# A change to a kernel

A Trainium2 kernel in Tile. Each change is traced through the code before it is run; then its result is given, and at the end why.

## The inputs

From the reference program:

~~~python
kernel_name = 'mk_gnn_preln_d1_gnn_r16_673c24'
~~~

The reference program's inputs, by name, type and shape:

~~~text
x: float32 [1024, 512]
src: int32 [16384]
dst: int32 [16384]
L0_gnn_cond: float32 [16, 256, 512]
L0_gnn_bn_w: float32 [512]
L0_gnn_bn_b: float32 [512]
L0_gnn_gcn_in_w: float32 [512, 512]
L0_gnn_gcn_in_b: float32 [512]
L0_gnn_gcn_out_w: float32 [512, 512]
L0_gnn_gcn_out_b: float32 [512]
L0_gnn_Wq: float32 [4, 512, 512]
L0_gnn_Wk: float32 [4, 512, 512]
L0_gnn_Wv: float32 [4, 512, 512]
L0_gnn_Wo: float32 [4, 512, 512]
L0_gnn_ln2_w: float32 [4, 512]
L0_gnn_ln2_b: float32 [4, 512]
L0_gnn_ln3_w: float32 [4, 512]
L0_gnn_ln3_b: float32 [4, 512]
L0_gnn_geglu_w: float32 [4, 512, 4096]
L0_gnn_geglu_b: float32 [4, 4096]
L0_gnn_ffo_w: float32 [4, 2048, 512]
L0_gnn_ffo_b: float32 [4, 512]
~~~

## The kernel

This version passes the check below. Parts that the changes do not touch are left out, as marked.

~~~python
from contextlib import ExitStack
import concourse.bass as bass
import concourse.tile as tile
from concourse import mybir
from concourse.masks import make_identity
from concourse._compat import with_exitstack
F32 = mybir.dt.float32
F16 = mybir.dt.float16
BF16 = mybir.dt.bfloat16
I32 = mybir.dt.int32
AF = mybir.ActivationFunctionType
OP = mybir.AluOpType
AX = mybir.AxisListType
P = 128
EPS = 1e-5
RSQRT_SEED = float(0x5F3759DF)
@with_exitstack
def gnn_kernel(
    ctx: ExitStack,
    tc: tile.TileContext,
    x: bass.AP,
    src: bass.AP,
# ... lines 23 to 43 left out
):
    nc = tc.nc
    N, D = x.shape
    E = src.shape[0]
    BS, M, DC = cond.shape
    L = Wq.shape[0]
    DFF = ffo_w.shape[1]
    H = 8
    DH = D // H
    NB = N // P
    KC = D // P
    HP = H // 2
    ET = E // P
    NPG = N // BS
    NG = NB
    R = DFF // D
    MB = M // P
    assert (D, DC, DH, NPG) == (512, 512, 64, 64) and M == 256
    const = ctx.enter_context(tc.tile_pool(name="const", bufs=1))
    slots = ctx.enter_context(tc.tile_pool(name="slots", bufs=36))
    work = ctx.enter_context(tc.tile_pool(name="work", bufs=10))
    hpool = ctx.enter_context(tc.tile_pool(name="hpool", bufs=1))
    rows = ctx.enter_context(tc.tile_pool(name="rows", bufs=2))
    small = ctx.enter_context(tc.tile_pool(name="small", bufs=4))
    dram = ctx.enter_context(tc.tile_pool(name="dram", bufs=1, space=bass.MemoryType.DRAM))
    psum = ctx.enter_context(tc.tile_pool(name="psum", bufs=8, space=bass.MemoryType.PSUM))
    def bank(name):
        return psum.tile([P, 512], F32, tag="bank", name=name)
    def t512(name, dtype=F32):
        return work.tile([P, 512], dtype, tag="t512", name=name)
    def slot(name):
        return slots.tile([P, 2, 512], F32, tag="slot", name=name)
    def slots_of(n, name):
        return [slot(f"{name}_{i}") for i in range(n)]
    def load_w(w2d, name):
        w = slots_of(2, name)
        for i in range(2):
            nc.sync.dma_start(
                w[i], w2d[2 * i * P:2 * (i + 1) * P, :].rearrange("(k p) f -> p k f", p=P)
            )
        return w
    def load_row(vec, offset, name):
        t = rows.tile([P, D], F32, tag="row", name=name)
        nc.sync.dma_start(
            t, bass.AP(tensor=vec.tensor, offset=vec.offset + offset, ap=[[0, P], [1, D]])
        )
        return t
    def four(t):
        return t.rearrange("p (a b) -> p a b", a=4)
    def rsqrt(var, name, eps=0.0):
        k = var.shape[1]
        def t(n, dtype=F32):
            return small.tile([P, k], dtype, tag=f"rs_{n}{k}", name=f"{n}_{name}",
                              bufs=4 if k == 1 else 2)
        v = t("v")
        nc.vector.tensor_scalar(v, var, float(eps), None, OP.add)
        half = t("half", I32)
        nc.vector.tensor_scalar(half, v.bitcast(I32), 1, None, OP.logical_shift_right)
        y = t("y")
        nc.vector.tensor_scalar(y.bitcast(I32), half, -1.0, RSQRT_SEED, OP.mult, OP.add)
        for i in range(3):
            a = t("a")
            nc.vector.scalar_tensor_tensor(a, y, -0.5, v, OP.mult, OP.mult)
            b = t("b")
            nc.vector.tensor_tensor(b, a, y, OP.mult)
            y2 = t("y")
            nc.vector.scalar_tensor_tensor(y2, b, 1.5, y, OP.add, OP.mult)
            y = y2
        return y
    def moments(xts, name):
        n = len(xts)
        mv = small.tile([P, 2 * n], F32, tag=f"mv{n}", name=f"mv_{name}", bufs=2)
        for i, xt in enumerate(xts):
            st = small.tile([P, 6], F32, tag="st", name=f"st_{name}_{i}")
            nc.vector.bn_stats(st, xt)
            nc.vector.bn_aggr(mv[:, 2 * i:2 * i + 2], st)
        return mv, rsqrt(mv.rearrange("p (n c) -> p n c", c=2)[:, :, 1], name, EPS)
    def scaled(xts, mv, rstd, name):
        xns = []
        for i, xt in enumerate(xts):
            xn = t512(f"xn_{name}_{i}")
            nc.vector.tensor_scalar(xn, xt, mv[:, 2 * i:2 * i + 1], rstd[:, i:i + 1],
                                    OP.subtract, OP.mult)
            xns.append(xn)
        return xns
    def normalised(xts, name):
        return scaled(xts, *moments(xts, name), name)
    def transposed(t, name):
        pt = bank(f"tr_{name}")
        for k in range(4):
            nc.tensor.transpose(pt[:, k * P:(k + 1) * P], t[:, k * P:(k + 1) * P], ident)
        return pt
    ident = const.tile([P, P], F32, name="ident")
    make_identity(nc, ident)
    ones = const.tile([P, 1], F32, name="ones")
    nc.vector.memset(ones, 1.0)
    cols = const.tile([P, 4 * L * KC + 2 * KC], F32, name="cols")
    gcols = const.tile([P, L * 2 * DFF // P], F32, name="gcols")
    dinv = const.tile([P, NB], F32, name="dinv")
    c_dram = dram.tile([NB, P, N], F32, name="c_dram")
    LN2W, LN2B, LN3W, LN3B = (i * L * KC for i in range(4))
    BNW = 4 * L * KC
    BNB = BNW + KC
    hall = hpool.tile([P, NB, D], F32, name="hall")
    h = [hall[:, nb, :] for nb in range(NB)]
    cond_dram = dram.tile([NG, P, 7 * 512], F32, name="cond_dram")
    def sums_of_b(t, b11, b12, b21, b22, t1, t2, t4, t_last=None):
        t.tensor_tensor(t1, b12, b11, OP.subtract)
        t.tensor_tensor(b12, b22, b12, OP.subtract)
        t.tensor_tensor(t2, b22, t1, OP.subtract)
        (t_last or t).tensor_tensor(t4, b21, t2, OP.subtract)
    def sums_of_a(t, a11, a12, a21, a22, s1, s2, s4):
        t.tensor_tensor(s1, a21, a22, OP.add)
        t.tensor_tensor(a21, a11, a21, OP.subtract)
        t.tensor_tensor(s2, s1, a11, OP.subtract)
        t.tensor_tensor(s4, a12, s2, OP.subtract)
    def halves_of(t):
        return t.rearrange("p (a b) -> p a b", a=2)
    def cond_blocks(t):
        b = [halves_of(t[i][:, j, :]) for i in range(4) for j in range(2)]
        return [b[0], b[1], b[3], b[6], b[4], b[5], b[2]]
    def prepare_cond(g):
        t = slots_of(4, f"ct_0_{g}")
        tiles = raw_conds.pop(g)
        for i, ctile in enumerate(tiles):
            pt = transposed(ctile, f"cond_{g}_{i}")
            r0 = (i % MB) * P
            to = t[i // MB].rearrange("p a (b c) -> p a b c", b=2)[:, :, :, r0:r0 + P]
            of = pt.rearrange("p (a b c) -> p a b c", a=2, b=2)
            if i % 2:
                nc.vector.tensor_copy(to, of)
            else:
                nc.scalar.copy(to, of)
        b = [t[i][:, j, :] for i in range(4) for j in range(2)]
        sums_of_b(nc.gpsimd, b[0], b[2], b[1], b[3], b[4], b[5], b[6])
        unsaved.append((g, t))
        return cond_blocks(t)
    unsaved, raw_conds = [], {}
    def fetch_cond(g):
        if g < NG:
            raw_conds[g] = [t512(f"cond_{g}_{i}") for i in range(2 * MB)]
            for i, ctile in enumerate(raw_conds[g]):
                nc.sync.dma_start(
                    ctile, cond[2 * g + i // MB, (i % MB) * P:(i % MB + 1) * P, :]
                )
    def save_conds():
        while unsaved:
            g, t = unsaved.pop()
            for i in range(4):
                to = cond_dram[g][:, 1024 * i:min(1024 * (i + 1), 3584)]
                nc.sync.dma_start(to, t[i].rearrange("p a b -> p (a b)")[:, :to.shape[1]])
    def load_cond(l, g):
        t = slots_of(4, f"ct_{l}_{g}")
        for i in range(4):
            of = cond_dram[g][:, 1024 * i:min(1024 * (i + 1), 3584)]
            nc.sync.dma_start(t[i].rearrange("p a b -> p (a b)")[:, :of.shape[1]], of)
        return cond_blocks(t)
    def next_cond(l, g):
        if g < NG:
            conds[l, g] = load_cond(l, g) if l else prepare_cond(g)
    conds = {}
    graph = ExitStack()
    gp = graph.enter_context(tc.tile_pool(name="graph", bufs=1))
    edges_i = gp.tile([ET, 2, P], I32, name="edges_i")
    nc.sync.dma_start(edges_i[:, 0, :], src.rearrange("(t p) -> t p", p=P))
    nc.scalar.dma_start(edges_i[:, 1, :], dst.rearrange("(t p) -> t p", p=P))
    xs = slots_of(NB // 2, "x")
    xb = [xs[nb // 2][:, nb % 2, :] for nb in range(NB)]
    for nb in range(NB):
        (nc.scalar if nb % 2 else nc.sync).dma_start(xb[nb], x[nb * P:(nb + 1) * P, :])
    w_in = load_w(gcn_in_w, "w_in")
    ids_f = slot("ids_f").rearrange("p a b -> p (a b)")
    nc.gpsimd.iota(ids_f, pattern=[[1, N]], base=0, channel_multiplier=0,
                   allow_small_or_imprecise_dtypes=True)
    ids = gp.tile([P, N], F16, name="ids")
    tid = gp.tile([P, 1], I32, name="tid")
    nc.gpsimd.iota(tid, pattern=[[0, 1]], base=0, channel_multiplier=1)
    n_cols = cols.shape[1]
    prow = gp.tile([n_cols, P], F32, name="prow")
    at = 0
# ... lines 224 to 229 left out
    grow = gp.tile([P, P], F32, name="grow")
    nc.gpsimd.dma_start(grow, geglu_b.rearrange("l (c p) -> (l c) p", p=P))
    WIN = 48
    AHEAD = (WIN - N // ET) // 2
    first_of = [min(max(t * (N // ET) - AHEAD, 0), N - WIN) for t in range(ET)]
    edges_f = gp.tile([ET, 3, P], F32, name="edges_f")
    nc.vector.tensor_copy(edges_f[:, 2, :], edges_i[:, 1, :])
    first = gp.tile([P, 2], F32, name="first")
# ... lines 238 to 240 left out
    part_i = gp.tile([ET, 2, P], I32, name="part_i")
    nc.vector.tensor_scalar(part_i[:, 0, :], edges_i[:, 0, :], P - 1, None, OP.bitwise_and)
    nc.vector.tensor_scalar(part_i[:, 1, :], edges_i[:, 0, :], 7, None, OP.logical_shift_right)
    high = gp.tile([ET, P], F32, name="high")
# ... lines 245 to 249 left out
    ends = gp.tile([P, 2], F32, name="ends")
    nc.vector.tensor_reduce(ends[:, 0:1], edges_f[:, 2, :], AX.X, OP.min)
    nc.vector.tensor_reduce(ends[:, 1:2], edges_f[:, 2, :], AX.X, OP.max)
    outside = gp.tile([P, 2], F32, name="outside")
    nc.vector.tensor_tensor(outside[:, 0:1], ends[:, 0:1], first[:, 0:1], OP.is_lt)
    nc.vector.tensor_tensor(outside[:, 1:2], ends[:, 1:2], first[:, 1:2], OP.is_ge)
    pe = bank("edges")
    for i in range(2):
        nc.tensor.transpose(pe[:, i * P:(i + 1) * P], edges_f[:, i, :], ident)
    pout = bank("outside")
    nc.tensor.matmul(pout[:1, :2], ones, outside, start=True, stop=True)
    pc = bank("pc")
    nc.tensor.transpose(pc[:, :n_cols], prow, ident[:n_cols, :n_cols])
    pg = bank("pg")
    nc.tensor.transpose(pg[:, :P], grow, ident)
    edges_t = gp.tile([P, 2, ET], F32, name="edges_t")
    nc.scalar.copy(edges_t, pe[:, :2 * P].rearrange("p (a b) -> p a b", a=2))
    low_t, key_t = edges_t[:, 0, :], edges_t[:, 1, :]
    n_out = gp.tile([1, 2], F32, name="n_out")
    nc.vector.tensor_copy(n_out, pout[:1, :2])
    total_out = gp.tile([1, 1], I32, name="total_out")
    nc.vector.tensor_tensor(total_out, n_out[:, 0:1], n_out[:, 1:2], OP.add)
    nc.scalar.copy(cols, pc[:, :n_cols])
    nc.scalar.copy(gcols, pg[:, :P])
    nc.scalar.copy(ids, ids_f)
    unsorted = nc.values_load(total_out, min_val=0, max_val=2 * P)
    h0T = [slots_of(2, f"h0T{i}") for i in range(2)]
    for i in range(2):
        blocks = range(4 * i, 4 * i + 4)
        for nb, xn in zip(blocks, normalised([xb[nb] for nb in blocks], f"x{i}")):
            pt = transposed(xn, f"x{nb}")
            c0 = (nb % 4) * P
# ... lines 282 to 284 left out
    bmv = small.tile([P, KC, 2], F32, tag="bmv", name="bmv", bufs=1)
    bst = small.tile([P, KC, 2, 6], F32, tag="bst", name="bst", bufs=1)
# ... lines 287 to 291 left out
    bvar = small.tile([P, KC], F32, tag="bvar", name="bvar", bufs=1)
    nc.vector.tensor_copy(bvar, bmv[:, :, 1])
    brs = rsqrt(bvar, "bn", EPS)
    bscale, bmean, bshift = (small.tile([P, KC], F32, tag=f"{n}", name=f"{n}", bufs=1)
                             for n in ("bscale", "bmean", "bshift"))
    nc.vector.tensor_tensor(bscale, brs, cols[:, BNW:BNW + KC], OP.mult)
    nc.vector.tensor_tensor(bmean, bmv[:, :, 0], bscale, OP.mult)
    nc.vector.tensor_tensor(bshift, cols[:, BNB:BNB + KC], bmean, OP.subtract)
    for i in range(2):
        for k in range(KC):
            hk = h0T[i][k // 2][:, k % 2, :]
            if k % 2:
                nc.vector.tensor_scalar(hk, hk, bscale[:, k:k + 1], bshift[:, k:k + 1],
                                        OP.mult, OP.add)
            else:
                nc.scalar.activation(hk, hk, AF.Identity, bias=bshift[:, k:k + 1],
                                     scale=bscale[:, k:k + 1])
    def project_block(nb, hT, w, name, hs, scale=None):
        ph = bank(f"hw_{name}_{nb}")
        c0 = (nb % 4) * P
        for k in range(KC):
            nc.tensor.matmul(ph, hT[nb // 4][k // 2][:, k % 2, c0:c0 + P],
                             w[k // 2][:, k % 2, :], start=(k == 0), stop=(k == KC - 1))
        if scale is None:
            nc.scalar.copy(hs[nb], ph)
        else:
            nc.vector.tensor_scalar(hs[nb], ph, scale[:, nb:nb + 1], None, OP.mult)
    def rows_of(name):
        pairs = slots_of(NB // 2, name)
        return [pairs[nb // 2][:, nb % 2, :] for nb in range(NB)]
    C = slots_of(NB, "c")
    by_source = [c.rearrange("p a (s n) -> p (a s) n", n=P) for c in C]
    sums_t = slot("sums_t").rearrange("p a b -> p (a b)")
    def sum_sources(d):
        nc.vector.tensor_reduce(sums_t[:, d * P:(d + 1) * P],
                                by_source[d].rearrange("p s n -> p n s"), AX.X, OP.add)
    def low_hot(t, name):
        hot = gp.tile([P, P], BF16, tag="low", name=name, bufs=6)
        nc.vector.tensor_scalar(hot, ids[:, :P], low_t[:, t:t + 1], None, OP.is_equal)
        return hot
    def touched(t):
        f = first_of[t]
        return range(f // P, (f + WIN - 1) // P + 1)
    acc, counted = {}, {}
    def count(t):
        low = low_hot(t, f"lo_{t}")
        hot = gp.tile([P, NB, WIN], BF16, tag="hot", name=f"hot_{t}", bufs=6)
        nc.vector.tensor_scalar(hot.rearrange("p s n -> p (s n)"), ids[:, :NB * WIN],
                                key_t[:, t:t + 1], None, OP.is_equal)
        for d in touched(t):
            begun = d in acc
            if not begun:
                acc[d] = [bank(f"cs_{d}_{i}") for i in range(2)]
            done = t + 1 == ET or d not in touched(t + 1)
            n0, n1 = max(first_of[t], d * P), min(first_of[t] + WIN, (d + 1) * P)
            for i in range(2):
                nc.tensor.matmul(
                    acc[d][i].rearrange("p (s n) -> p s n", n=P)[:, :, n0 - d * P:n1 - d * P],
                    low, hot[:, 4 * i:4 * i + 4, n0 - first_of[t]:n1 - first_of[t]],
                    start=not begun, stop=done, skip_group_check=True)
                if done:
                    nc.scalar.copy(C[d][:, i, :], acc[d][i])
            if done:
                counted[d] = t
        for d, when in list(counted.items()):
            if t - when >= 10 or t + 1 == ET:
                sum_sources(d)
                del counted[d]
    def count_any():
        pe = bank("edges_any")
        for i, of in enumerate((edges_f[:, 2, :], high)):
            nc.tensor.transpose(pe[:, i * P:(i + 1) * P], of, ident)
        both = slot("both")[:, :, :ET]
        nc.vector.tensor_copy(both, pe[:, :2 * P].rearrange("p (a b) -> p a b", a=2))
        masks = slot("masks").rearrange("p a (s t) -> p (a s) t", t=ET)
        for s in range(NB):
            nc.vector.tensor_scalar(masks[:, s, :], both[:, 1, :], float(s), None, OP.is_equal)
        for half in range(2):
            of = [bank(f"ca_{half}_{s}") for s in range(NB)]
            for t in range(ET):
                low = low_hot(t, f"la_{half}_{t}")
                for s in range(NB):
                    hot = gp.tile([P, 512], BF16, tag="hot", name=f"ha_{half}_{t}_{s}", bufs=6)
                    nc.vector.tensor_scalar(hot, ids[:, half * 512:(half + 1) * 512],
                                            both[:, 0, t:t + 1], masks[:, s, t:t + 1],
                                            OP.is_equal, OP.mult)
                    nc.tensor.matmul(of[s], low, hot, start=(t == 0), stop=(t == ET - 1))
            for s in range(NB):
                for q in range(4):
                    nc.scalar.copy(by_source[half * 4 + q][:, s, :], of[s][:, q * P:(q + 1) * P])
        for d in range(NB):
            sum_sources(d)
    raw_wk, raw_wv = load_w(Wk[0], "wk_0"), load_w(Wv[0], "wv_0")
    fetch_cond(0)
    fetch_cond(1)
    hs_in = rows_of("hs_in")
    for nb in range(NB):
        project_block(nb, h0T, w_in, "in", hs_in)
        for t in range(nb * ET // NB, (nb + 1) * ET // NB):
            count(t)
        if nb == NB // 2:
            next_cond(0, 0)
    with tc.If(unsorted > 0):
        count_any()
    pdeg = bank("deg")
    for d in range(NB):
        nc.tensor.matmul(pdeg[:, d:d + 1], sums_t[:, d * P:(d + 1) * P], ones,
                         start=True, stop=True, skip_group_check=True)
    deg = small.tile([P, NB], F32, tag="deg", name="deg", bufs=1)
    nc.vector.tensor_scalar(deg, pdeg[:, :NB], 1.0, None, OP.add)
    nc.vector.tensor_copy(dinv, rsqrt(deg, "deg"))
    for d in range(NB):
        nc.sync.dma_start(c_dram[d], C[d].rearrange("p a b -> p (a b)"))
    def aggregate(hs, name, emit):
        for d in range(NB):
            pa = bank(f"agg_{name}_{d}")
            for s in range(NB):
                nc.tensor.matmul(pa, by_source[d][:, s, :], hs[s],
                                 start=(s == 0), stop=(s == NB - 1))
            emit(d, pa, hs[d])
    bias_in = load_row(gcn_in_b, 0, "bias_in")
    def into_h(d, pa, own):
        nc.vector.tensor_tensor(h[d], pa, own, OP.add)
        nc.vector.scalar_tensor_tensor(h[d], h[d], dinv[:, d:d + 1], bias_in, OP.mult, OP.add)
    for nb in range(NB):
        own = hs_in[nb]
        if nb % 2:
            nc.vector.tensor_scalar(own, own, dinv[:, nb:nb + 1], None, OP.mult)
        else:
            nc.scalar.mul(own, own, dinv[:, nb:nb + 1])
    def acc_tile(name):
        return accs.tile([P, 512], F32, tag="acc", name=name)
    def norm(blocks, name):
        return dict(zip(blocks, normalised([h[nb] for nb in blocks], name)))
    def turn(xn, to_halves, c0, wcol, bcol, name, by=(0, 1)):
        pt = transposed(xn, name)
        for k in range(KC):
            to = to_halves[k // 2][:, k % 2, c0:c0 + P]
            of = pt[:, k * P:(k + 1) * P]
            w, b = cols[:, wcol + k:wcol + k + 1], cols[:, bcol + k:bcol + k + 1]
            if by[k % 2]:
                nc.vector.tensor_scalar(to, of, w, b, OP.mult, OP.add)
            else:
                nc.scalar.activation(to, of, AF.Identity, bias=b, scale=w)
    def blocks_of_w(w):
        return [w[k][:, :, d * M:(d + 1) * M] for d in range(2) for k in range(2)]
    def weight_sums(w, name):
        s = slots_of(2, name)
        blk = blocks_of_w(w)
        s1, s2, s4 = (halves_of(s[i // 2][:, i % 2, :]) for i in range(3))
        sums_of_a(nc.gpsimd, *blk, s1, s2, s4)
        return [blk[0], blk[1], s4, blk[3], s1, s2, blk[2]]
    def multiply(to, left, right, cols_of, start):
        for n, (l0, l1, r0, r1) in enumerate(cols_of):
            at = to if len(cols_of) == 1 else to[:, n * (r1 - r0):(n + 1) * (r1 - r0)]
            for k in range(2):
                nc.tensor.matmul(at, left[:, k, l0:l1], right[:, k, r0:r1],
                                 start=start and n == 0 and k == 0,
                                 stop=n == len(cols_of) - 1 and k == 1, skip_group_check=True)
    def seven(name, product, c11, c12, c21, c22, s1=None):
        b, c, d = (bank(f"{n}_{name}") for n in ("pb", "pc", "pd"))
        begun = s1 is not None
        if not begun:
            a = bank(f"pa_{name}")
            product(0, a, True)
            s1 = acc_tile(f"s1_{name}")
            nc.scalar.copy(s1, a)
        product(5, b, True)
        u2 = acc_tile(f"u2_{name}")
        nc.vector.tensor_tensor(u2, b, s1, OP.add)
        product(6, c, True)
        u3 = acc_tile(f"u3_{name}")
        nc.vector.tensor_tensor(u3, c, u2, OP.add)
        product(4, d, True)
        nc.vector.tensor_tensor(c22, halves_of(d), halves_of(u3), OP.add)
        if not begun:
            product(1, a, False)
            nc.scalar.copy(c11, halves_of(a))
        product(3, c, False)
        nc.vector.tensor_tensor(c21, halves_of(c), halves_of(u2), OP.add)
        product(2, d, False)
        nc.vector.tensor_tensor(c12, halves_of(d), halves_of(u2), OP.add)
    def blocks_out(t):
        return [t[d][:, :, b * M:(b + 1) * M] for d in range(2) for b in range(2)]
    def of_k(w, right):
        return lambda i, to, start: multiply(
            to, w[i], right[i], [(c * P, (c + 1) * P, 0, M) for c in range(2)], start)
    def of_v(w, right):
        return lambda i, to, start: multiply(
            to, right[i], w[i], [(c * P, (c + 1) * P, 0, M) for c in range(2)], start)
    def kv(l, g, wk, wv, between=lambda: None, begun=None):
        right = conds.pop((l, g))
        if begun is None:
            kT, v, s1 = slots_of(2, f"kT_{l}_{g}"), slots_of(2, f"v_{l}_{g}"), (None, None)
        else:
            kT, v, s1 = begun
        k11, k12, k21, k22 = blocks_out(kT)
        v11, v21, v12, v22 = blocks_out(v)
        seven(f"k_{l}_{g}", of_k(wk, right), k11, k12, k21, k22, s1[0])
        between()
        seven(f"v_{l}_{g}", of_v(wv, right), v11, v12, v21, v22, s1[1])
        return kT, v
    def begin_kv(l, g, wk, wv):
        right = conds[l, g]
        kT, v = slots_of(2, f"kT_{l}_{g}"), slots_of(2, f"v_{l}_{g}")
        firsts = slot(f"s1_{l}_{g}")
        s1 = [firsts[:, i, :] for i in range(2)]
        a = [bank(f"pa_{x}_{l}_{g}") for x in "kv"]
        of = [of_k(blocks_of_w(wk), right), of_v(blocks_of_w(wv), right)]
        for i in range(2):
            of[i](0, a[i], True)
            nc.scalar.copy(s1[i], a[i])
        for i in range(2):
            of[i](1, a[i], False)
            nc.scalar.copy(blocks_out((kT, v)[i])[0], halves_of(a[i]))
        return kT, v, s1
    def scores(l, g, qT, kT):
        c0 = (g % 4) * P
        probs = []
        banks = [bank(f"sc_{l}_{g}_{u}") for u in range(4)]
        for c2 in range(2):
            for a in range(2):
                for j in range(2):
                    pj = slice(j * DH, (j + 1) * DH)
                    for b in range(2):
                        nc.tensor.matmul(
                            banks[2 * c2 + j][b * NPG:(b + 1) * NPG, a * M:(a + 1) * M],
                            qT[g // 4][c2][pj, a, c0 + b * NPG:c0 + (b + 1) * NPG],
                            kT[c2][pj, a, b * M:(b + 1) * M], start=True, stop=True)
        for u in range(4):
            ps3 = banks[u].rearrange("p (a m) -> p a m", a=2)
            nmax = small.tile([P, 2], F32, tag="nmax", name=f"nmax_{l}_{g}_{u}")
            nc.vector.tensor_reduce(nmax, ps3, AX.X, OP.max, negate=True)
            pr = t512(f"pr_{l}_{g}_{u}")
            pr3 = pr.rearrange("p (a m) -> p a m", a=2)
            tot = small.tile([P, 2], F32, tag="tot", name=f"tot_{l}_{g}_{u}")
            for a in range(2):
                nc.scalar.activation(pr3[:, a, :], ps3[:, a, :], AF.Exp,
                                     bias=nmax[:, a:a + 1], accum_out=tot[:, a:a + 1])
            inv = small.tile([P, 2], F32, tag="inv", name=f"inv_{l}_{g}_{u}")
            nc.vector.reciprocal(inv, tot)
            for a in range(2):
                nc.vector.tensor_scalar(pr3[:, a, :], pr3[:, a, :], inv[:, a:a + 1], None, OP.mult)
            probs.append(pr)
        return probs
    def mix(l, g, probs, v, between=lambda: None):
        oT = t512(f"oT_{l}_{g}")
        po = bank(f"po_{l}_{g}")
# ... lines 540 to 552 left out
        last = None
# ... lines 554 to 571 left out
    def attn_out(l, g, oT, wo):
        pw = bank(f"pw_{l}_{g}")
        for c in range(HP):
            nc.tensor.matmul(pw, oT[:, c * P:(c + 1) * P], wo[c // 2][:, c % 2, :],
                             start=(c == 0), stop=(c == HP - 1))
        nc.vector.tensor_tensor(h[g], pw, h[g], OP.add)
    def order7(blk, s1, s2, s4):
        return [blk[0], blk[1], s4, blk[3], s1, s2, blk[2]]
    def load_geglu(l, r):
        return [load_w(geglu_w[l][:, r * D:(r + 1) * D], f"wval_{l}_{r}"),
                load_w(geglu_w[l][:, DFF + r * D:DFF + (r + 1) * D], f"wgate_{l}_{r}")]
    def load_out(l, r):
        return load_w(ffo_w[l][r * D:(r + 1) * D, :], f"wff_{l}_{r}")
    def geglu_weights(l, r, wval, wgate):
        s = slots_of(3, f"ges_{l}_{r}")
        sums_of_a(nc.gpsimd, *wval, *wgate, *s)
        return order7([*wval, *wgate], *s)
    def out_weights(t, l, r, wff):
        s = slots_of(2, f"wffs_{l}_{r}")
        b11, b12, b21, b22 = (wff[k][:, :, d * M:(d + 1) * M] for k in range(2) for d in range(2))
        t1, t2, t4 = (halves_of(s[i // 2][:, i % 2, :]) for i in range(3))
        sums_of_b(t, b11, b12, b21, b22, t1, t2, t4)
        return [b11, b21, b22, t4, t1, t2, b12]
    class Quad:
        def __init__(self, l, r, c, left, right, fT):
            self.n, self.c, self.fT = f"{l}_{r}_{c}", c, fT
            self.cv = l * 2 * DFF // P + r * KC + c
            self.left, self.right = left, right
        def product(self, i, to, start):
            multiply(to, self.left[i], self.right[i],
                     [(self.c * P, (self.c + 1) * P, 0, 512)], start)
        def first(self):
            self.a = bank(f"ga_{self.n}")
            self.product(0, self.a, True)
            self.s1 = acc_tile(f"gs1_{self.n}")
            nc.scalar.copy(self.s1, self.a)
        def second(self):
            self.product(1, self.a, False)
        def gate(self, pre, name):
            cg = self.cv + DFF // P
            nc.scalar.activation(pre, pre, AF.Gelu, bias=gcols[:, cg:cg + 1])
        def rest(self):
# ... lines 614 to 634 left out
            return lambda: nc.vector.scalar_tensor_tensor(f0, self.a, bias, g0, OP.add, OP.mult)
    def quads_of(l, r, left, right):
        fT = [slots_of(2, f"fT_{l}_{r}_{i}") for i in range(2)]
        return fT, slots_of(3, f"fs_{l}_{r}"), [Quad(l, r, c, left, right, fT) for c in range(KC)]
    def geglu(quads, fT, s, begun, beside=lambda c: None):
        for c, q in enumerate(quads):
            if not begun:
# ... lines 642 to 656 left out
        return order7([*fT[0], *fT[1]], *s)
    def ffn_out(l, r, s, left, right, last):
        n = f"{l}_{r}_{s}"
        t = nc.vector if last else nc.gpsimd
        a, b, c, d = (bank(f"{x}_{n}") for x in ("fa", "fb", "fc", "fd"))
        h11, h12, h21, h22 = (hall[:, 4 * i + 2 * s:4 * i + 2 * s + 2, j * M:(j + 1) * M]
                              for i in range(2) for j in range(2))
        def product(i, to, start):
            multiply(to, left[i], right[i],
                     [((2 * s + q) * P, (2 * s + q + 1) * P, 0, M) for q in range(2)], start)
        product(0, a, True)
        s1 = acc_tile(f"fs1_{n}")
        nc.scalar.copy(s1, a)
        product(6, c, True)
        s7 = acc_tile(f"fs7_{n}")
        nc.scalar.copy(s7, c)
        product(4, d, True)
        nc.vector.tensor_tensor(h22, halves_of(d), h22, OP.add)
        product(5, b, True)
        u2 = acc_tile(f"fu2_{n}")
        nc.vector.tensor_tensor(u2, b, s1, OP.add)
        t.tensor_tensor(h21, halves_of(u2), h21, OP.add)
        t.tensor_tensor(h12, halves_of(u2), h12, OP.add)
        t.tensor_tensor(s7, s7, u2, OP.add)
        t.tensor_tensor(h22, halves_of(s7), h22, OP.add)
        product(1, a, False)
        nc.vector.tensor_tensor(h11, halves_of(a), h11, OP.add)
        product(3, c, False)
        nc.vector.tensor_tensor(h21, halves_of(c), h21, OP.add)
        product(2, d, False)
        nc.vector.tensor_tensor(h12, halves_of(d), h12, OP.add)
    xns = {}
    def into_h_and_norm(d, pa, own):
        into_h(d, pa, own)
        xns.update(norm([d], f"ln2_0_{d}"))
        if d == 1:
            next_cond(0, 1)
        if d >= 2:
            turn_first(0, [d - 2])
    def turn_first(l, blocks):
        for nb in blocks:
            xn, c0 = xns.pop(nb), nb % 4 * P
            if l < L:
                turn(xn, lnT[nb // 4], c0, LN2W + l * KC, LN2B + l * KC, f"ln2_{l}_{nb}")
            else:
                pt = transposed(xn, f"hT_{nb}")
                for k in range(2):
                    nc.scalar.copy(lnT[nb // 4][k][:, :, c0:c0 + P],
                                   four(pt)[:, 2 * k:2 * k + 2, :])
    lnT = [slots_of(2, f"ln2T_0_{i}") for i in range(2)]
    begun = begin_kv(0, 0, raw_wk, raw_wv)
    aggregate(hs_in, "in", into_h_and_norm)
    graph.close()
    accs = ctx.enter_context(tc.tile_pool(name="accs", bufs=6))
    def load_rest(l):
        return (load_w(Wq[l], f"wq_{l}"), load_w(Wo[l], f"wo_{l}"),
                load_row(ffo_b, l * D, f"ffb_{l}"))
    def load_projections(l):
        wk, wv = load_w(Wk[l], f"wk_{l}"), load_w(Wv[l], f"wv_{l}")
        wk, wv = weight_sums(wk, f"wks_{l}"), weight_sums(wv, f"wvs_{l}")
        next_cond(l, 0)
        return (wk, wv, *load_rest(l))
    def load_last():
        w = load_w(gcn_out_w, "w_out")
        bias = load_row(gcn_out_b, 0, "bias_out")
        again = slots_of(NB, "ce")
        for d in range(NB):
            by_source[d] = again[d].rearrange("p a (s n) -> p (a s) n", n=P)
            nc.sync.dma_start(again[d].rearrange("p a b -> p (a b)"), c_dram[d])
        return w, bias
    projections = (weight_sums(raw_wk, "wks_0"), weight_sums(raw_wv, "wvs_0"), *load_rest(0))
    left_to_turn = [NB - 2, NB - 1]
    for l in range(L):
        wk, wv, wq, wo, ffb = projections
        kv_next = kv(l, 0, wk, wv, begun=begun)
        begun = None
        turn_first(l, left_to_turn)
        if l:
            next_cond(l, 1)
        qT = []
        for i in range(2):
            qt = slots_of(2, f"qT_{l}_{i}")
            for c in range(HP):
                pq = bank(f"pq_{l}_{i}_{c}")
                for k in range(KC):
                    nc.tensor.matmul(pq, wq[k // 2][:, k % 2, c * P:(c + 1) * P],
                                     lnT[i][k // 2][:, k % 2, :],
                                     start=(k == 0), stop=(k == KC - 1))
# ... lines 745 to 748 left out
        right = [ln3T[0][0], ln3T[0][1], ln3T[1][1], ln3S[2], ln3S[0], ln3S[1], ln3T[1][0]]
        def ln3_norm(nb):
            ln3_scale(nb, moments([h[nb]], f"ln3_{l}_{nb}"))
        def ln3_scale(nb, of):
            xns[nb], = scaled([h[nb]], *of, f"ln3_{l}_{nb}")
            nc.gpsimd.tensor_tensor(h[nb], h[nb], ffb, OP.add)
        def ln3_turn(nb, by=(0, 1)):
            turn(xns.pop(nb), ln3T[nb // 4], nb % 4 * P, LN3W + l * KC, LN3B + l * KC,
                 f"ln3_{l}_{nb}", by)
        def ln3_sums(t, nb):
            c0 = nb % 4 * P
            of = [ln3T[i][k][:, :, c0:c0 + P] for k in range(2) for i in range(2)]
            sums_of_b(t, *of, *(x[:, :, c0:c0 + P] for x in ln3S), nc.gpsimd)
# ... lines 762 to 785 left out
        kT, v = kv_next
# ... lines 787 to 802 left out
        ln3_sums(nc.vector, g)
        last = l == L - 1
        lnT = None
        base, fetched = [], {}
        def fetch_x(nb):
            fetched[nb] = t512(f"x_again_{nb}")
            nc.sync.dma_start(fetched[nb], x[nb * P:(nb + 1) * P, :])
        def base_of(nb):
            if not base:
                base.extend(rows_of("base"))
                fetch_x(0)
            if nb + 1 < NB:
                fetch_x(nb + 1)
            xt = fetched.pop(nb)
            xn, = normalised([xt], f"again_{nb}")
            nc.vector.scalar_tensor_tensor(base[nb], xn, 0.0, xt, OP.max, OP.add)
        def after_set(which):
            if last:
                xns.update({nb: h[nb] for nb in which})
            else:
                for i in range(0, len(which), 2):
                    xns.update(norm(which[i:i + 2], f"ln2_{l + 1}_{which[i]}"))
        for r in range(R):
            if r:
                wff = out_weights(nc.gpsimd, l, r, raw_out)
            else:
                raw_out = load_out(l, 0)
            if r + 1 < R:
                raw = load_geglu(l, r + 1)
            if r:
                fT, fS, quads = quads_of(l, r, left, right)
                beside = lambda c: None
                if last and r >= R - 2:
                    beside = lambda c: base_of(4 * (r - R + 2) + c)
            else:
                wff = []
                beside = lambda c: wff.extend(
                    out_weights(nc.vector, l, 0, raw_out) if c == 2 else [])
            fT = geglu(quads, fT, fS, not r, beside)
            if r + 1 < R:
                raw_out = load_out(l, r + 1)
                left = geglu_weights(l, r + 1, *raw)
                for s in range(2):
                    ffn_out(l, r, s, fT, wff, False)
            else:
                lnT = [slots_of(2, f"ln2T_{l + 1}_{i}") for i in range(2)]
                if last:
                    w_out, bias_out = load_last()
                else:
                    projections = load_projections(l + 1)
                ffn_out(l, r, 0, fT, wff, True)
                after_set([0, 1, 4, 5])
                ffn_out(l, r, 1, fT, wff, True)
                turn_first(l + 1, [0, 1, 4, 5])
                left_to_turn = [2, 3, 6, 7]
                after_set(left_to_turn)
    turn_first(L, left_to_turn)
    def into_out(d, pa, own):
        nc.gpsimd.tensor_tensor(base[d], base[d], bias_out, OP.add)
        ot = t512(f"ot_{d}")
        nc.vector.tensor_tensor(ot, pa, own, OP.add)
        nc.vector.scalar_tensor_tensor(ot, ot, dinv[:, d:d + 1], base[d], OP.mult, OP.add)
        nc.sync.dma_start(out[d * P:(d + 1) * P, :], ot)
    hs_out = rows_of("hs_out")
    for nb in range(NB):
        project_block(nb, lnT, w_out, "out", hs_out, dinv)
    aggregate(hs_out, "out", into_out)
_INS = [
# ... lines 871 to 876 left out
def kernel(**inputs):
# ... lines 878 to 883 left out
    arrays, args = {}, []
    for name in _INS:
        a = _np.ascontiguousarray(inputs[name])
        arrays[f"in_{name}_dram"] = a
        args.append(
            nc.dram_tensor(
# ... lines 890 to 893 left out
    args.append(
        nc.dram_tensor("out_0_dram", shape, _mybir.dt.float32, kind="ExternalOutput").ap()
# ... lines 896 to 901 left out
~~~

## The check

Each version is built for the chip and then run in the instruction-level simulator with its race detector on. The run must end, and the outputs must be finite and agree with the reference within bounds. A version can fail by a data race, a semaphore race, a deadlock, NaN or inf, wrong values, a read of memory that it has not written, or a refusal by the build. The simulator fills memory that was never written with NaN and refuses most reads of bytes that still belong to an earlier tile. Tile gives a tile its slot at its first write; tiles of one tag take their slots in the order in which the code first writes them, while other ready work may be reordered; a deadlock over slots is found when the kernel is built. The race detector takes semaphore waits and drains, with what follows from them, as order. Queue order serves between TensorE's matmuls and transposes, except in the row-tile case below; on another engine it does not order a compute instruction's write after an earlier compute instruction's read, whatever the distance. It also counts as data races, when nothing orders them, two engines on one PSUM bank and 32-partition quadrant, reads included; two matmuls from different row tiles of one tiling mode into one bank and quadrant; and two Pool instructions in which different Q7 cores both read or both write the same 16 partitions, the cores being counted from each operand's start partition. A wait on an engine's compute instruction covers its earlier compute instructions. Most reads of SBUF or PSUM bytes last written under another tensor's name are refused, padding included.

## Change 1, to the kernel above

~~~diff
--- before.py
+++ after.py
@@ -202,6 +202,37 @@
         if g < NG:
             conds[l, g] = load_cond(l, g) if l else prepare_cond(g)
     conds = {}
+    def blocks_of_w(w):
+        return [w[k][:, :, d * M:(d + 1) * M] for d in range(2) for k in range(2)]
+    def multiply(to, left, right, cols_of, start):
+        for n, (l0, l1, r0, r1) in enumerate(cols_of):
+            at = to if len(cols_of) == 1 else to[:, n * (r1 - r0):(n + 1) * (r1 - r0)]
+            for k in range(2):
+                nc.tensor.matmul(at, left[:, k, l0:l1], right[:, k, r0:r1],
+                                 start=start and n == 0 and k == 0,
+                                 stop=n == len(cols_of) - 1 and k == 1, skip_group_check=True)
+    def blocks_out(t):
+        return [t[d][:, :, b * M:(b + 1) * M] for d in range(2) for b in range(2)]
+    def of_k(w, right):
+        return lambda i, to, start: multiply(
+            to, w[i], right[i], [(c * P, (c + 1) * P, 0, M) for c in range(2)], start)
+    def of_v(w, right):
+        return lambda i, to, start: multiply(
+            to, right[i], w[i], [(c * P, (c + 1) * P, 0, M) for c in range(2)], start)
+    def begin_kv(l, g, wk, wv):
+        right = conds[l, g]
+        kT, v = slots_of(2, f"kT_{l}_{g}"), slots_of(2, f"v_{l}_{g}")
+        firsts = slot(f"s1_{l}_{g}")
+        s1 = [firsts[:, i, :] for i in range(2)]
+        a = [bank(f"pa_{x}_{l}_{g}") for x in "kv"]
+        of = [of_k(blocks_of_w(wk), right), of_v(blocks_of_w(wv), right)]
+        for i in range(2):
+            of[i](0, a[i], True)
+            nc.scalar.copy(s1[i], a[i])
+        for i in range(2):
+            of[i](1, a[i], False)
+            nc.scalar.copy(blocks_out((kT, v)[i])[0], halves_of(a[i]))
+        return kT, v, s1
     graph = ExitStack()
     gp = graph.enter_context(tc.tile_pool(name="graph", bufs=1))
     edges_i = gp.tile([ET, 2, P], I32, name="edges_i")
@@ -265,6 +296,8 @@
     edges_t = gp.tile([P, 2, ET], F32, name="edges_t")
     nc.scalar.copy(edges_t, pe[:, :2 * P].rearrange("p (a b) -> p a b", a=2))
     low_t, key_t = edges_t[:, 0, :], edges_t[:, 1, :]
+    minus_low = gp.tile([P, ET], F32, name="minus_low")
+    nc.scalar.mul(minus_low, pe[:, :P], -1.0)
     n_out = gp.tile([1, 2], F32, name="n_out")
     nc.vector.tensor_copy(n_out, pout[:1, :2])
     total_out = gp.tile([1, 1], I32, name="total_out")
@@ -306,56 +339,72 @@
             else:
                 nc.scalar.activation(hk, hk, AF.Identity, bias=bshift[:, k:k + 1],
                                      scale=bscale[:, k:k + 1])
-    def project_block(nb, hT, w, name, hs, scale=None):
+    def project_steps(nb, hT, w, name, hs, scale=None):
         ph = bank(f"hw_{name}_{nb}")
         c0 = (nb % 4) * P
         for k in range(KC):
             nc.tensor.matmul(ph, hT[nb // 4][k // 2][:, k % 2, c0:c0 + P],
-                             w[k // 2][:, k % 2, :], start=(k == 0), stop=(k == KC - 1))
+                             w[k // 2][:, k % 2, :], start=(k == 0), stop=(k == KC - 1),
+                             skip_group_check=True)
+            yield
         if scale is None:
             nc.scalar.copy(hs[nb], ph)
         else:
             nc.vector.tensor_scalar(hs[nb], ph, scale[:, nb:nb + 1], None, OP.mult)
+    def project_block(*args):
+        for _ in project_steps(*args):
+            pass
     def rows_of(name):
         pairs = slots_of(NB // 2, name)
         return [pairs[nb // 2][:, nb % 2, :] for nb in range(NB)]
     C = slots_of(NB, "c")
     by_source = [c.rearrange("p a (s n) -> p (a s) n", n=P) for c in C]
     sums_t = slot("sums_t").rearrange("p a b -> p (a b)")
-    def sum_sources(d):
+    pdeg = bank("deg")
+    def degrees(d):
         nc.vector.tensor_reduce(sums_t[:, d * P:(d + 1) * P],
                                 by_source[d].rearrange("p s n -> p n s"), AX.X, OP.add)
+        nc.tensor.matmul(pdeg[:, d:d + 1], sums_t[:, d * P:(d + 1) * P], ones,
+                         start=True, stop=True, skip_group_check=True)
     def low_hot(t, name):
         hot = gp.tile([P, P], BF16, tag="low", name=name, bufs=6)
         nc.vector.tensor_scalar(hot, ids[:, :P], low_t[:, t:t + 1], None, OP.is_equal)
         return hot
+    def low_hots(t, n):
+        off = gp.tile([P, n, P], BF16, tag="off", name=f"off_{t}", bufs=2)
+        for i in range(n):
+            nc.scalar.activation(off[:, i, :], ids[:, :P], AF.Abs, bias=minus_low[:, t + i:t + i + 1])
+        nc.scalar.activation(off, off, AF.Relu, bias=1.0, scale=-1.0)
+        return [off[:, i, :] for i in range(n)]
+    HALF = P // 2
+    acc, counted, lows = {}, {}, {}
     def touched(t):
         f = first_of[t]
-        return range(f // P, (f + WIN - 1) // P + 1)
-    acc, counted = {}, {}
+        return range(f // HALF, (f + WIN - 1) // HALF + 1)
     def count(t):
-        low = low_hot(t, f"lo_{t}")
-        hot = gp.tile([P, NB, WIN], BF16, tag="hot", name=f"hot_{t}", bufs=6)
+        if t % 8 == 0:
+            lows.update(zip(range(t + 4, t + 8), low_hots(t + 4, 4)))
+        low = lows.pop(t) if t in lows else low_hot(t, f"lo_{t}")
+        hot = gp.tile([P, NB, WIN], BF16, tag="hot", name=f"hot_{t}", bufs=10)
         nc.vector.tensor_scalar(hot.rearrange("p s n -> p (s n)"), ids[:, :NB * WIN],
                                 key_t[:, t:t + 1], None, OP.is_equal)
-        for d in touched(t):
-            begun = d in acc
+        for j in touched(t):
+            begun = j in acc
             if not begun:
-                acc[d] = [bank(f"cs_{d}_{i}") for i in range(2)]
-            done = t + 1 == ET or d not in touched(t + 1)
-            n0, n1 = max(first_of[t], d * P), min(first_of[t] + WIN, (d + 1) * P)
-            for i in range(2):
-                nc.tensor.matmul(
-                    acc[d][i].rearrange("p (s n) -> p s n", n=P)[:, :, n0 - d * P:n1 - d * P],
-                    low, hot[:, 4 * i:4 * i + 4, n0 - first_of[t]:n1 - first_of[t]],
-                    start=not begun, stop=done, skip_group_check=True)
-                if done:
-                    nc.scalar.copy(C[d][:, i, :], acc[d][i])
+                acc[j] = bank(f"cs_{j}")
+            done = t + 1 == ET or j not in touched(t + 1)
+            n0, n1 = max(first_of[t], j * HALF), min(first_of[t] + WIN, (j + 1) * HALF)
+            to = acc[j].rearrange("p (s n) -> p s n", n=HALF)
+            nc.tensor.matmul(to[:, :, n0 - j * HALF:n1 - j * HALF],
+                             low, hot[:, :, n0 - first_of[t]:n1 - first_of[t]],
+                             start=not begun, stop=done, skip_group_check=True)
             if done:
-                counted[d] = t
+                nc.scalar.copy(by_source[j // 2][:, :, j % 2 * HALF:(j % 2 + 1) * HALF], to)
+                if j % 2:
+                    counted[j // 2] = t
         for d, when in list(counted.items()):
-            if t - when >= 10 or t + 1 == ET:
-                sum_sources(d)
+            if t - when >= 8:
+                degrees(d)
                 del counted[d]
     def count_any():
         pe = bank("edges_any")
@@ -366,42 +415,51 @@
         masks = slot("masks").rearrange("p a (s t) -> p (a s) t", t=ET)
         for s in range(NB):
             nc.vector.tensor_scalar(masks[:, s, :], both[:, 1, :], float(s), None, OP.is_equal)
-        for half in range(2):
-            of = [bank(f"ca_{half}_{s}") for s in range(NB)]
+        for quarter in range(4):
+            of = [bank(f"ca_{quarter}_{s}") for s in range(4)]
+            n0 = quarter * 2 * P
             for t in range(ET):
-                low = low_hot(t, f"la_{half}_{t}")
-                for s in range(NB):
-                    hot = gp.tile([P, 512], BF16, tag="hot", name=f"ha_{half}_{t}_{s}", bufs=6)
-                    nc.vector.tensor_scalar(hot, ids[:, half * 512:(half + 1) * 512],
-                                            both[:, 0, t:t + 1], masks[:, s, t:t + 1],
-                                            OP.is_equal, OP.mult)
-                    nc.tensor.matmul(of[s], low, hot, start=(t == 0), stop=(t == ET - 1))
-            for s in range(NB):
-                for q in range(4):
-                    nc.scalar.copy(by_source[half * 4 + q][:, s, :], of[s][:, q * P:(q + 1) * P])
+                low = low_hot(t, f"la_{quarter}_{t}")
+                for s in range(4):
+                    hot = t512(f"ha_{quarter}_{t}_{s}", BF16).rearrange("p (a n) -> p a n", a=2)
+                    for i in range(2):
+                        nc.vector.tensor_scalar(hot[:, i, :], ids[:, n0:n0 + 2 * P],
+                                                both[:, 0, t:t + 1],
+                                                masks[:, 2 * s + i, t:t + 1],
+                                                OP.is_equal, OP.mult)
+                    nc.tensor.matmul(of[s], low, hot.rearrange("p a n -> p (a n)"),
+                                     start=(t == 0), stop=(t == ET - 1))
+            for s in range(4):
+                for i in range(2):
+                    for q in range(2):
+                        nc.scalar.copy(by_source[2 * quarter + q][:, 2 * s + i, :],
+                                       of[s][:, (2 * i + q) * P:(2 * i + q + 1) * P])
         for d in range(NB):
-            sum_sources(d)
+            degrees(d)
     raw_wk, raw_wv = load_w(Wk[0], "wk_0"), load_w(Wv[0], "wv_0")
     fetch_cond(0)
     fetch_cond(1)
     hs_in = rows_of("hs_in")
-    for nb in range(NB):
-        project_block(nb, h0T, w_in, "in", hs_in)
-        for t in range(nb * ET // NB, (nb + 1) * ET // NB):
-            count(t)
-        if nb == NB // 2:
+    steps = (step for nb in range(NB) for step in project_steps(nb, h0T, w_in, "in", hs_in))
+    for t in range(ET):
+        if t % (ET // (NB * KC)) == 0:
+            next(steps)
+        count(t)
+        if t == ET // 2:
             next_cond(0, 0)
+    for _ in steps:
+        pass
+    begun = begin_kv(0, 0, raw_wk, raw_wv)
+    for d in counted:
+        degrees(d)
     with tc.If(unsorted > 0):
         count_any()
-    pdeg = bank("deg")
-    for d in range(NB):
-        nc.tensor.matmul(pdeg[:, d:d + 1], sums_t[:, d * P:(d + 1) * P], ones,
-                         start=True, stop=True, skip_group_check=True)
     deg = small.tile([P, NB], F32, tag="deg", name="deg", bufs=1)
     nc.vector.tensor_scalar(deg, pdeg[:, :NB], 1.0, None, OP.add)
     nc.vector.tensor_copy(dinv, rsqrt(deg, "deg"))
     for d in range(NB):
         nc.sync.dma_start(c_dram[d], C[d].rearrange("p a b -> p (a b)"))
+    next_cond(0, 1)
     def aggregate(hs, name, emit):
         for d in range(NB):
             pa = bank(f"agg_{name}_{d}")
@@ -433,21 +491,12 @@
                 nc.vector.tensor_scalar(to, of, w, b, OP.mult, OP.add)
             else:
                 nc.scalar.activation(to, of, AF.Identity, bias=b, scale=w)
-    def blocks_of_w(w):
-        return [w[k][:, :, d * M:(d + 1) * M] for d in range(2) for k in range(2)]
     def weight_sums(w, name):
         s = slots_of(2, name)
         blk = blocks_of_w(w)
         s1, s2, s4 = (halves_of(s[i // 2][:, i % 2, :]) for i in range(3))
         sums_of_a(nc.gpsimd, *blk, s1, s2, s4)
         return [blk[0], blk[1], s4, blk[3], s1, s2, blk[2]]
-    def multiply(to, left, right, cols_of, start):
-        for n, (l0, l1, r0, r1) in enumerate(cols_of):
-            at = to if len(cols_of) == 1 else to[:, n * (r1 - r0):(n + 1) * (r1 - r0)]
-            for k in range(2):
-                nc.tensor.matmul(at, left[:, k, l0:l1], right[:, k, r0:r1],
-                                 start=start and n == 0 and k == 0,
-                                 stop=n == len(cols_of) - 1 and k == 1, skip_group_check=True)
     def seven(name, product, c11, c12, c21, c22, s1=None):
         b, c, d = (bank(f"{n}_{name}") for n in ("pb", "pc", "pd"))
         begun = s1 is not None
@@ -471,14 +520,6 @@
         nc.vector.tensor_tensor(c21, halves_of(c), halves_of(u2), OP.add)
         product(2, d, False)
         nc.vector.tensor_tensor(c12, halves_of(d), halves_of(u2), OP.add)
-    def blocks_out(t):
-        return [t[d][:, :, b * M:(b + 1) * M] for d in range(2) for b in range(2)]
-    def of_k(w, right):
-        return lambda i, to, start: multiply(
-            to, w[i], right[i], [(c * P, (c + 1) * P, 0, M) for c in range(2)], start)
-    def of_v(w, right):
-        return lambda i, to, start: multiply(
-            to, right[i], w[i], [(c * P, (c + 1) * P, 0, M) for c in range(2)], start)
     def kv(l, g, wk, wv, between=lambda: None, begun=None):
         right = conds.pop((l, g))
         if begun is None:
@@ -491,20 +532,6 @@
         between()
         seven(f"v_{l}_{g}", of_v(wv, right), v11, v12, v21, v22, s1[1])
         return kT, v
-    def begin_kv(l, g, wk, wv):
-        right = conds[l, g]
-        kT, v = slots_of(2, f"kT_{l}_{g}"), slots_of(2, f"v_{l}_{g}")
-        firsts = slot(f"s1_{l}_{g}")
-        s1 = [firsts[:, i, :] for i in range(2)]
-        a = [bank(f"pa_{x}_{l}_{g}") for x in "kv"]
-        of = [of_k(blocks_of_w(wk), right), of_v(blocks_of_w(wv), right)]
-        for i in range(2):
-            of[i](0, a[i], True)
-            nc.scalar.copy(s1[i], a[i])
-        for i in range(2):
-            of[i](1, a[i], False)
-            nc.scalar.copy(blocks_out((kT, v)[i])[0], halves_of(a[i]))
-        return kT, v, s1
     def scores(l, g, qT, kT):
         c0 = (g % 4) * P
         probs = []
@@ -689,10 +716,12 @@
     def into_h_and_norm(d, pa, own):
         into_h(d, pa, own)
         xns.update(norm([d], f"ln2_0_{d}"))
-        if d == 1:
-            next_cond(0, 1)
         if d >= 2:
             turn_first(0, [d - 2])
+    def ready_first(l, blocks):
+        for i in range(0, len(blocks), 2):
+            pair = blocks[i:i + 2]
+            xns.update({nb: h[nb] for nb in pair} if l == L else norm(pair, f"ln2_{l}_{pair[0]}"))
     def turn_first(l, blocks):
         for nb in blocks:
             xn, c0 = xns.pop(nb), nb % 4 * P
@@ -704,7 +733,6 @@
                     nc.scalar.copy(lnT[nb // 4][k][:, :, c0:c0 + P],
                                    four(pt)[:, 2 * k:2 * k + 2, :])
     lnT = [slots_of(2, f"ln2T_0_{i}") for i in range(2)]
-    begun = begin_kv(0, 0, raw_wk, raw_wv)
     aggregate(hs_in, "in", into_h_and_norm)
     graph.close()
     accs = ctx.enter_context(tc.tile_pool(name="accs", bufs=6))
@@ -728,7 +756,7 @@
     left_to_turn = [NB - 2, NB - 1]
     for l in range(L):
         wk, wv, wq, wo, ffb = projections
-        kv_next = kv(l, 0, wk, wv, begun=begun)
+        kv_next = kv(l, 0, wk, wv, lambda: ready_first(l, left_to_turn[2:]) if l else None, begun)
         begun = None
         turn_first(l, left_to_turn)
         if l:
@@ -808,20 +836,11 @@
             fetched[nb] = t512(f"x_again_{nb}")
             nc.sync.dma_start(fetched[nb], x[nb * P:(nb + 1) * P, :])
         def base_of(nb):
-            if not base:
-                base.extend(rows_of("base"))
-                fetch_x(0)
             if nb + 1 < NB:
                 fetch_x(nb + 1)
             xt = fetched.pop(nb)
             xn, = normalised([xt], f"again_{nb}")
             nc.vector.scalar_tensor_tensor(base[nb], xn, 0.0, xt, OP.max, OP.add)
-        def after_set(which):
-            if last:
-                xns.update({nb: h[nb] for nb in which})
-            else:
-                for i in range(0, len(which), 2):
-                    xns.update(norm(which[i:i + 2], f"ln2_{l + 1}_{which[i]}"))
         for r in range(R):
             if r:
                 wff = out_weights(nc.gpsimd, l, r, raw_out)
@@ -835,6 +854,9 @@
                 if last and r >= R - 2:
                     beside = lambda c: base_of(4 * (r - R + 2) + c)
             else:
+                if last:
+                    base.extend(rows_of("base"))
+                    fetch_x(0)
                 wff = []
                 beside = lambda c: wff.extend(
                     out_weights(nc.vector, l, 0, raw_out) if c == 2 else [])
@@ -851,11 +873,12 @@
                 else:
                     projections = load_projections(l + 1)
                 ffn_out(l, r, 0, fT, wff, True)
-                after_set([0, 1, 4, 5])
+                ready_first(l + 1, [0, 1, 4, 5])
                 ffn_out(l, r, 1, fT, wff, True)
                 turn_first(l + 1, [0, 1, 4, 5])
                 left_to_turn = [2, 3, 6, 7]
-                after_set(left_to_turn)
+                ready_first(l + 1, left_to_turn[:2])
+    ready_first(L, left_to_turn[2:])
     turn_first(L, left_to_turn)
     def into_out(d, pa, own):
         nc.gpsimd.tensor_tensor(base[d], base[d], bias_out, OP.add)
~~~

### Trace

1. The hunks in order:
 - `blocks_of_w`, `multiply`, `blocks_out`, `of_k`, `of_v` and `begin_kv` move up unchanged.
 - `minus_low`, [P, ET] F32 in the graph pool, is written by ScalarE from `pe`.
 - `project_block` becomes a generator, `project_steps`, with one matmul per step.
 - `pdeg` moves up, and `degrees` joins the reduction and its matmul.
 - `low_hots` builds four one-hots on ScalarE, tag `off`, 2 bufs.
 - `count` uses one bank per 64 destinations, with `hot` at 10 bufs.
 - `count_any` works in quarters, with 4 banks and `t512` hots.
 - The main loop goes by `t`; `begin_kv` precedes the If; `next_cond(0, 1)` follows the `c_dram` stores.
 - `ready_first` replaces `after_set`, partly inside `kv`. `base` and `fetch_x(0)` move to r = 0.

2. Sizes. `pe[:, :2 * P]` viewed with a=2 fills [P, 2, ET], so ET = 128. `iota` over N fills a slot of 1024, so N = 1024 and NB = 8. `gcols` takes P columns, so L·DFF = 8192; `base_of(4 * (r - R + 2) + c)` under `if r` must reach all 8 blocks, which needs R of at least 3, and L = 4, DFF = 2048, R = 4 fits. `N // ET` is 8, AHEAD is 20, and `first_of[t]` is 8t−20 clamped to 0..976.

3. Moved helpers: are their names bound at the call? `slot`, `bank` and `halves_of` stand above. `begin_kv` reads `conds[0, 0]`, set at t = 64. It reads only raw blocks 0 and 1; `weight_sums` later rewrites block 2 in place (`a21`), which `begin_kv` does not use. Closed.

4. `minus_low`: `pe[:, :P]` is the transpose of `edges_f[:, 0]`, the same half that becomes `low_t`. ScalarE may read PSUM. Columns t+4..t+7 are used; the largest t with t % 8 == 0 is 120, giving 124..127, inside 128.

5. Does `low_hots` give an exact one-hot? `Abs(ids - low)` holds integers 0..127, exact in BF16. `Relu(1 - off)` is 1 at difference 0 and 0 from 1 upward. The Relu reads and writes the same elements of one tile; Tile makes it wait for the four Abs writes. The bias 1.0 is a constant, which the Trainium skill's ScalarE page allows as an immediate. All of `off` is written before a matmul reads a slice. The third `off` tile (t = 16) waits for matmuls t = 4..7, earlier in the code, so no cycle.

6. `count` by hand.
 - t = 0: f = 0, `touched` = {0}; bank cs_0 gets columns 0..47 of each of 8 sources with start=True.
 - t = 5: f = 20, f+47 = 67, so j = 0 and 1; j = 1 starts with columns 0..3.
 - t = 64: f = 492, window 492..539, j = 7 and 8.
 - t = 117: f = 916, window to 963, so j = 15 starts with columns 0..3.
 - t = 122: f = 956, j = 14 and 15; t = 123 has f = 964, so j = 14 is done here.
 - t = 127: f = 976, j = 15 done.
 Could a column be read before it is written? Windows step by 8 with width 48, so all 64 columns of each half are covered. The first matmul clears the bank's bits; by the Trainium skill's PSUM page, later ones without the flag overwrite where the bit is clear and add where it is set. Each bank holds one group only. The output is at most 8·48 = 384 columns of one bank. Right on every trip.

7. `by_source[j // 2][:, :, ...]` receives the [P, 8, 64] bank; even and odd halves together fill 128. `counted` is set at the odd half, after the even one is done. d = 6 is done at t = 114 (f at 115 is 900, half 14) and summed at 122. d = 7 is done at 127 and is left for `for d in counted: degrees(d)`. So all eight `pdeg` columns are written before `deg` reads them. Each is a single start=True matmul; clearing bits leaves the other columns' data. When the If runs, the columns are simply written again.

8. Generator: `ET // (NB * KC)` = 4, so 32 `next` calls at t = 0, 4, ..., 124. Each fourth `next` call after the first copies the previous `ph` before opening the next bank; the final loop does the last copy. No StopIteration. The call with `dinv` is positional, which `*args` carries.

9. Banks: at most two `cs`, one `ph`, one `pdeg`, leaving four for the transposes of `prepare_cond`. In the If: `pdeg`, `edges_any` and four `ca` make six, and the next quarter's four wait on copies already issued. `begin_kv` adds two that its own copies free. Can any wait close on itself? Each holder's last access, except those of `pdeg` and of the few `cs`, `ph`, `ca` and `begin_kv` banks still in use, precedes the waiting write, and `pdeg` takes only one slot.

10. `count_any`: hot columns are (i, 256), and `of[s]` column (2i+q)·128 goes to source 2s+i, destination block 2·quarter+q, matching `n0 = quarter * 2 * P`. Both halves of hot are written before the matmul. `t512` has ten slots, of which the four `cond_1` tiles are held over the If, leaving six.

11. `slots`, 36: at `next_cond(0, 1)` the holders are C 8, raw weights 4, hs_in 4, ct_0_0 4, kT and v 4, s1 1, ct_0_1 4, that is 29, and `lnT` brings 33. In counting, xs and ids_f are finished, and h0T and w_in end before `begin_kv`. It fits.

12. `ready_first`: for l ≥ 1, blocks 2 and 3 are normed at the end of the layer before, and 6, 7 inside `kv`, before `turn_first` pops all four. `kv` itself writes no `h`. At l = 0, `between` does nothing and 6, 7 come from the aggregate. At L, `ready_first(L, left_to_turn[2:])` puts in the last two. No key is missing.

13. `base` and `fetch_x(0)`: tiles get slots at their first write, so the early `rows_of` costs nothing. `x_again_0` holds one `t512` slot from r = 0 to r = 2. Lines of `rest` and `geglu` are left out, so their use of `t512` cannot be counted; the later phase already holds up to two such tiles.

14. SBUF. Growth: hot was max(768, 1024)·6 = 6144 and is 768·10 = 7680; off adds 2048, minus_low 512; together +4096. Total: slots 147456, work 20480, hpool 16384, rows 4096, sum 188416. Graph: edges_i 1024, ids 2048, prow 512, grow 512, edges_f 1536, part_i 1024, high 512, edges_t 1024, minus_low 512, low 1536, hot 7680, off 2048, sum 19968, plus about 224 in tiny tiles. Const about 1376. Small, with 32-byte rounding, about 2688. This gives about 212672 against about 208 KiB. It fits by this sum, though narrowly; left-out lines and the rounding decide the last few hundred bytes, and no printed line exceeds the limit.

15. Weighing: no order, bank or index fault appears. The riskiest new access is the window matmul into the 64-wide bank `acc[j]`, closed by `start=not begun` and the full column coverage of step 6. The remaining doubt is the narrow SBUF sum. The forecast is a pass.

Verdict before the run: it passes the check (chance of passing: 77 in 100).

### Result

The version deadlocked.

~~~text
DeadlockException: Deadlock detected!
Tile ffb_1_14505 (needed by I-14506, InstDMACopy from kernel.py::87) is waiting for a slot of tag 'row' of pool 'rows' (bufs=2); all of that tag's slots are held by bias_in_10670, ffb_0_11090.
Tile ha_0_0_0_1297 (needed by I-1276, BassTileConditionalBlock from kernel.py::455) is waiting for a slot of tag 't512' of pool 'work' (bufs=10); only 4 of that tag's slots are held (by cond_1_0_411, cond_1_1_412, cond_1_2_413, cond_1_3_414), but this control-flow block can't start until as many are free as its body uses.
If the tiles on a line above must be live at the same time, raise bufs= for their tag or give some of them another tag.
  line 920, in kernel: with _tile.TileContext(nc) as tc:
~~~

## Trying a fix

The block of `with tc.If(unsorted > 0)` cannot start: its `ha_` tiles now come from `t512`, `bufs=10`, and a block needs as many free slots as its body uses. Only `cond_1_0` to `cond_1_3` hold any, so more than the six free ones are wanted. Their last reads are the transposes of `next_cond(0, 1)`, which the change put behind the If; their banks are first written after the body's banks. The wait closes on itself. The `ffb_1` line follows from it: `bias_in` waits for the aggregate, which reads `by_source` after the If. Steps 9 and 10 took the remaining slots as enough. The same slip is likely in `bank`: the body names 17 tiles of 8 buffers, while `pdeg` is held across the block. Both holders must end before it, `pdeg` at least if that guess is right. A wider `hot` tag would cost scarce SBUF.

~~~diff
--- before.py
+++ after.py
@@ -362,8 +362,8 @@
     sums_t = slot("sums_t").rearrange("p a b -> p (a b)")
     pdeg = bank("deg")
-    def degrees(d):
+    def degrees(d, to=pdeg):
         nc.vector.tensor_reduce(sums_t[:, d * P:(d + 1) * P],
                                 by_source[d].rearrange("p s n -> p n s"), AX.X, OP.add)
-        nc.tensor.matmul(pdeg[:, d:d + 1], sums_t[:, d * P:(d + 1) * P], ones,
+        nc.tensor.matmul(to[:, d:d + 1], sums_t[:, d * P:(d + 1) * P], ones,
                          start=True, stop=True, skip_group_check=True)
     def low_hot(t, name):
@@ -435,6 +435,8 @@
                         nc.scalar.copy(by_source[2 * quarter + q][:, 2 * s + i, :],
                                        of[s][:, (2 * i + q) * P:(2 * i + q + 1) * P])
+        again = bank("deg_any")
         for d in range(NB):
-            degrees(d)
+            degrees(d, again)
+        nc.vector.tensor_scalar(deg, again[:, :NB], 1.0, None, OP.add)
     raw_wk, raw_wv = load_w(Wk[0], "wk_0"), load_w(Wv[0], "wv_0")
     fetch_cond(0)
@@ -453,12 +455,12 @@
     for d in counted:
         degrees(d)
+    next_cond(0, 1)
+    deg = small.tile([P, NB], F32, tag="deg", name="deg", bufs=1)
+    nc.vector.tensor_scalar(deg, pdeg[:, :NB], 1.0, None, OP.add)
     with tc.If(unsorted > 0):
         count_any()
-    deg = small.tile([P, NB], F32, tag="deg", name="deg", bufs=1)
-    nc.vector.tensor_scalar(deg, pdeg[:, :NB], 1.0, None, OP.add)
     nc.vector.tensor_copy(dinv, rsqrt(deg, "deg"))
     for d in range(NB):
         nc.sync.dma_start(c_dram[d], C[d].rearrange("p a b -> p (a b)"))
-    next_cond(0, 1)
     def aggregate(hs, name, emit):
         for d in range(NB):
~~~

Before the If, `prepare_cond(1)` frees the four `cond_1` tiles and `deg` takes the sums out of `pdeg`, so `t512` and `bank` can empty. The body refills `deg` from its own `deg_any`. The `slot` tag holds 30 tiles there, 32 with `both` and `masks`, below 36. SBUF does not grow. What remains is the narrow SBUF sum and a later wait over slots that the first one hid; a pass is more likely than not. Chance of passing: 77 in 100.

The patched version passed the check.

The run confirms that nothing waits in a circle any longer, though the patched version was not run on a chip. The patch cures the fault. It gives up the place of `next_cond(0, 1)` behind the `c_dram` stores. The change did not first put that call behind the If: before it, `into_h_and_norm` made the call at `d == 1`, inside the aggregate, which also comes after the If. What is new for `t512` is that the body takes its `ha_` tiles from it. Of "Both holders must end before it", the message shows the part about the `cond_1` tiles. The part about `pdeg` is not shown: the `deg_any` hunks were not tested apart, and the message lists no `bank` wait. The printed code shows no further `tc.If`.

## Why change 1 failed

The rule is the message's: here, for `t512`, the control-flow block starts only when as many slots are free as its body uses. Momentary live tiles inside it do not set that demand. The body writes 4·128·4 = 2048 `t512` tiles, so it likely asks for the whole tag.

Before the change, `hot` was a `gp` tag that only `count` and the body used, and `pdeg` was first written after the If.

On a chip. The build stops while the instructions are being ordered, so no program exists and nothing reaches a chip.

The trace in hindsight. Step 10 went wrong with the right numbers on the page: "`t512` has ten slots, of which the four `cond_1` tiles are held over the If, leaving six." It assumed that six slots could rotate inside the body as in straight-line code. Comparing the body's many `t512` tiles with six free slots, and asking where the last reader of `cond_1` is written, would have raised the question.

Step 9 reasoned alike about `bank`: it counts the live banks, six at once, and lets `pdeg` stay held because it takes one slot. No run tested whether that one held bank matters too.

Step 11 counted at `next_cond(0, 1)`, after the last read of `sums_t`, and holds there. During the If of the failing version, with `sums_t` and without `ct_0_1`, the count is 26, and 28 of 36 with `both` and `masks`; the patched version brings it to 32. Step 15 then named a count matmul as riskiest and passed over the If.

To carry over. When a `tc.If` body uses a tag that outside code uses too, count the slots still held at the If by tiles that the body does not use and whose last reader is written after it, and compare the rest with all the slots that the body uses of that tag, not with its momentary live tiles.
